# A change to a kernel

A Trainium2 kernel in Tile for eight cores. Each change is traced through the code before it is run; then its result is given, and at the end why.

## The inputs

From the reference program:

~~~python
kernel_name = 'mk_sandwich_d1_jaxref_r4_07a4d1'
~~~

The reference program's inputs, by name, type and shape, before any split over the cores:

~~~text
L0_attn_inputs: bfloat16 [4, 512, 1024]
L0_attn_conv_w: bfloat16 [3, 1024, 768]
L0_attn_conv_b: bfloat16 [768]
L0_attn_wq: bfloat16 [256, 16, 64]
L0_attn_bq: bfloat16 [16, 64]
L0_attn_wk: bfloat16 [256, 16, 64]
L0_attn_bk: bfloat16 [16, 64]
L0_attn_wv: bfloat16 [256, 16, 64]
L0_attn_bv: bfloat16 [16, 64]
L0_attn_wo: bfloat16 [16, 64, 256]
L0_attn_bo: bfloat16 [256]
L0_attn_proj_w: bfloat16 [256, 1024]
L0_attn_proj_b: bfloat16 [1024]
L0_ffn_A: bfloat16 [4, 16, 1024]
L0_ffn_B: bfloat16 [4, 1024, 16]
L0_ffn_Wr: bfloat16 [4, 1024]
~~~

## The kernel

This version passes the check below.

~~~python
import functools
import math
import ml_dtypes
import numpy as np
import concourse.bass as bass
from concourse import mybir
from concourse.libnrt import (
    PhysicalAddress,
    get_dma_mask_from_physical,
    logical_to_physical_core_id,
)
from concourse.masks import make_causal_mask, make_identity
BF = mybir.dt.bfloat16
H = mybir.dt.float16
F32 = mybir.dt.float32
ALU = mybir.AluOpType
ACT = mybir.ActivationFunctionType
AX = mybir.AxisListType
EPS = 1e-5
NODE = 128
CHIP = 8
def input_shard_spec():
    return {}
@functools.cache
def _route(phys, logical, node_id_4):
    base = logical - logical % CHIP
    pd = logical_to_physical_core_id(base, node_id_4, trn_type="TRN2")
    assert pd // CHIP == phys // CHIP
    mask = get_dma_mask_from_physical(phys, pd)
    pa = PhysicalAddress.from_phys(pd)
    return pa.rid, pa.pnc, mask, logical % CHIP
ORDER = """
17P 101D 104D 0P 18D 13P 1P 14A 2P 3P 19P 4P 20A 5P 6P 7P 35P 8P 28P 36P 29D 9P 10P 11P 32D 30A 15P 37P 38P 39P 33A 40P
41P 42P 43P 12A 44P 45P 16A 46P 62P 47D 75P 48P 76D 21P 49D 63P 79P 22D 50P 31S 25D 99P 23A 64P 65P 51D 66P 34S 67P 26A
80D 68P 69P 70P 100D 24S 71P 57P 72P 58D 73P 110P 27S 74D 113P 111D 59P 77P 60D 81P 118S 114D 78A 115D 52P 102P 82A 53D
83P 180P 87D 61S 181P 54P 182P 55D 183P 88A 184P 185P 84D 56S 186P 187P 188P 103D 85A 112D 90P 89S 107P 95D 116P 189P
117D 190P 86S 108D 96A 91D 191P 126P 192D 127P 92A 109D 97P 128D 119P 131P 98D 193P 120D 93P 194A 132P 121S 94D 197P
135D 195P 199P 198D 129P 196A 130P 200D 136A 203P 212P 134A 204D 205P 124G 133P 214P 125B 206D 138A 201P 139A 141D 137D
202A 207P 140A 208A 209P 143D 142D 163A 148D 147D 144D 210P 149D 150D 152A 145D 164G 151D 122P 146D 153A 211D 154A 123D
216P 215P 156D 155D 157D 213P 158D 161A 162G 218D 159P 105P 217A 160D 106D 165P 167P 221A 168D 166P 220D 169A 170A 219A
174D 222A 224D 175H 171D 223A 246A 225D 172H 226D 177G 227D 247G 231D 228D 176O 235A 230D 229D 232D 236A 233D 237A 234D
173O 238D 239D 240D 241D 244A 245G 242P 179O 243D 248P 249P 251D 250P 252A 253A 257D 254D 258H 178O 255H 260G 259O 256O
262O 261O
"""
class Plan:
    ENGINES = {"P": "PE", "A": "ACT", "D": "DVE", "G": "POOL", "O": "OUT", "S": "SP", "B": "BAR", "H": "HOP", "-": "-"}
    def __init__(self, slots, free):
        self.ops, self.slots, self.free = [], dict(slots), dict(free)
        self.acc, self.arrive = {}, {}
    def arrival(self, key, when):
        self.arrive[key] = when
    def op(self, dur, fn, r=(), w=(), cfg=0, skip=None):
        n = len(self.ops)
        r, w = ([k if isinstance(k, (str, Bank)) else id(k) for k in keys] for keys in (r, w))
        deps = {}
        ready = 0
        for key in (*r, *w):
            ready = max(ready, self.arrive.get(key, 0))
            hist = self.acc.setdefault(key, [])
            if isinstance(key, Bank):
                if hist:
                    deps[hist[-1]] = 1
            elif key in r:
                for m in hist:
                    deps[m] = 1
            if isinstance(key, Bank) or key in w:
                hist.append(n)
        self.ops.append(dict(dur=dur, fn=fn, deps=list(deps), ready=ready, cfg=cfg, skip=skip,
                             banks=[k for k in (*r, *w) if isinstance(k, Bank)]))
    def run(self, order):
        done = set()
        for word in order.split():
            i, e = int(word[:-1]), Plan.ENGINES[word[-1]]
            assert done.issuperset(self.ops[i]["deps"])
            done.add(i)
            self.ops[i]["fn"](e)
        assert len(done) == len(self.ops)
class Bank:
    def __init__(self, alloc, tag, shape, dt):
        self.alloc, self.tag, self.shape, self.dt, self.tile = alloc, tag, shape, dt, None
    def __getitem__(self, idx):
        if self.tile is None:
            self.tile = self.alloc(self.shape, self.dt, self.tag)
        return self.tile[idx]
def kernel(tc, ins, outs):
    nc = tc.nc
    v, s, g, pe, sp = nc.vector, nc.scalar, nc.gpsimd, nc.tensor, nc.sync
    x_in = ins["L0_attn_inputs"].rearrange("b s d -> (b s) d")
    out = outs[0].rearrange("b s d -> (b s) d").rearrange("(r t p) d -> t p r d", r=8, t=2)
    from contextlib import ExitStack
    with ExitStack() as st:
        wp = st.enter_context(tc.sbuf_pool(name="w", bufs=1))
        ap = st.enter_context(tc.sbuf_pool(name="a", bufs=2))
        sm = st.enter_context(tc.sbuf_pool(name="s", bufs=4))
        pp = st.enter_context(tc.psum_pool(name="p", bufs=1))
        def ps(shape, dt=F32, tag="m"):
            return pp.tile(shape, dt, name=tag, tag=tag, bufs=1 if tag in ("cv", "v") else 2)
        cw_d = ins["L0_attn_conv_w"].rearrange("t (k p) o -> p t k o", p=128)
        TAPS = (1, 2, 0)
        order = [(tap, k) for tap in TAPS for k in range(8)]
        cqk, cv_ = {}, {}
        qk_chunks, v_chunks = [], []
        for tap in TAPS:
            for k0, n in ((0, 3), (3, 3), (6, 2)) if tap == 1 else ((0, 4), (4, 4)):
                w = wp.tile([128, n, 512], BF, name=f"cqk{tap}_{k0}")
                qk_chunks.append((w, cw_d[:, tap, k0:k0 + n, 0:512]))
                for i in range(n):
                    cqk[tap, k0 + i] = w[:, i, :]
            w = wp.tile([128, 8, 256], BF, name=f"cv{tap}")
            v_chunks.append((w, cw_d[:, tap, :, 512:768]))
            for k in range(8):
                cv_[tap, k] = w[:, k, :]
        def cweight(c, tap, k, j):
            if c == 2:
                return cv_[tap, k][:, j * 128:(j + 1) * 128]
            return cqk[tap, k][:, (2 * c + j) * 128:(2 * c + j + 1) * 128]
        def load(pairs):
            for w, d in pairs:
                sp.dma_start(out=w[:], in_=d)
        s.dma_start(out=qk_chunks[0][0][:], in_=qk_chunks[0][1])
        s.preload_act_table_set("natural_log_exp_and_others")
        pid = sp.partition_id()
        par = pid % 2
        halo_row = (pid // 2) * 512 + 256 - par
        x_sb = []
        for t in range(2):
            xt = wp.tile([128, 1024], BF, name=f"x{t}")
            sp.dma_start(out=xt[:], in_=x_in[bass.ds(pid * 256 + t * 128, 128), :])
            x_sb.append(xt)
        load(qk_chunks[1:3])
        xh = wp.tile([1, 1024], BF, name="xh")
        sp.dma_start(out=xh[:], in_=x_in[bass.ds(halo_row, 1), :])
        msk_d = nc.inline_tensor(np.array([[0, 1], [1, 0]], dtype=ml_dtypes.bfloat16), name="halo_mask")
        hm = wp.tile([1, 2], BF, name="hm")
        sp.dma_start(out=hm[:], in_=msk_d[bass.ds(par, 1), :])
        load(qk_chunks[3:])
        AW = wp.tile([80, 1024], BF, name="AW")
        g.memset(AW[64:80, :], 0.0)
        AWr = wp.tile([128, 8, 80], BF, name="AWr")
        pwT = wp.tile([128, 8, 256], BF, name="pwT")
        Bn = wp.tile([128, 8, 4, 16], BF, name="Bn")
        bias_rows = wp.tile([32, 128], BF, name="bias_rows")
        pb = wp.tile([1, 1024], BF, name="pb")
        wq, wk, wv = (wp.tile([128, 2, 1024], BF, name=nm) for nm in ("wq", "wk", "wv"))
        load([(w, ins[f"L0_attn_{nm}"].rearrange("(k p) h e -> p k (h e)", p=128))
              for w, nm in ((wq, "wq"), (wk, "wk"), (wv, "wv"))])
        load(v_chunks)
        pw = wp.tile([128, 2, 1024], BF, name="pw")
        sp.dma_start(out=AW[0:64, :], in_=ins["L0_ffn_A"].rearrange("e r f -> (e r) f"))
        sp.dma_start(out=AW[64:68, :], in_=ins["L0_ffn_Wr"][:, :])
        sp.dma_start(out=pw[:], in_=ins["L0_attn_proj_w"].rearrange("(k p) d -> p k d", p=128))
        wo = wp.tile([128, 8, 256], BF, name="wo")
        sp.dma_start(
            out=wo[:],
            in_=ins["L0_attn_wo"].rearrange("h e w -> (h e) w").rearrange("(k p) w -> p k w", p=128),
        )
        sp.dma_start_transpose(out=AWr[:], in_=AW[:])
        sp.dma_start_transpose(out=pwT[:], in_=ins["L0_attn_proj_w"][:, :])
        warm = wp.tile([128, 512], BF, name="warm")
        v.memset(warm[:], 0.0)
        eps_t = wp.tile([128, 1], F32, name="eps_t")
        v.memset(eps_t[:], EPS)
        ln4_t = wp.tile([128, 1], F32, name="ln4_t")
        v.memset(ln4_t[:], math.log(4.0))
        ident = wp.tile([128, 128], BF, name="ident")
        make_identity(nc, ident[:])
        identh = wp.tile([128, 128], H, name="identh")
        g.tensor_copy(out=identh[:], in_=ident[:])
        g.dma_start(out=bias_rows[0:6, :], in_=ins["L0_attn_conv_b"].rearrange("(a p) -> a p", p=128))
        r0 = 6
        for nm in ("bq", "bv"):
            g.dma_start(
                out=bias_rows[r0:r0 + 8, :],
                in_=ins[f"L0_attn_{nm}"].rearrange("h e -> (h e)").rearrange("(a p) -> a p", p=128),
            )
            r0 += 8
        g.dma_start(out=bias_rows[22:24, :], in_=ins["L0_attn_bo"].rearrange("(a p) -> a p", p=128))
        g.dma_start(out=bias_rows[24:32, :], in_=ins["L0_attn_proj_b"].rearrange("(a p) -> a p", p=128))
        g.dma_start(out=pb[:], in_=ins["L0_attn_proj_b"].rearrange("(a p) -> a p", a=1))
        cmask = wp.tile([128, 128], F32, name="cmask")
        make_causal_mask(nc, cmask[:], mask_val=1e9)
        over = wp.tile([128, 128], BF, name="over")
        g.memset(over[:], 1.0 / 1024)
        row0 = wp.tile([128, 128], BF, name="row0")
        g.memset(row0[:], 0.0)
        g.memset(row0[0:1, :], 1.0)
        pbA = wp.tile([128, 68], H, name="pbA")
        pbc = wp.tile([128, 1024], H, name="pbc")
        g.memset(pbA[:], 0.0)
        g.memset(pbc[:], 0.0)
        low = wp.tile([128, 4, 4], F32, name="low")
        g.memset(low[:], 1.0)
        g.affine_select(out=low[:], in_=low[:], pattern=[[1, 4], [-1, 4]], compare_op=ALU.is_gt, fill=0.0, base=0,
                        channel_multiplier=0)
        def rstd_of(var_ap, p=128, scale=1.0):
            r = sm.tile([128, 1], F32, name="rstd", tag="rstd")
            ln = sm.tile([128, 1], F32, name="ln", tag="ln")
            s.activation(out=ln[:p], in_=var_ap, func=ACT.Ln, bias=eps_t[:p], scale=scale)
            s.activation(out=r[:p], in_=ln[:p], func=ACT.Exp, scale=-0.5)
            return r
        def stats(src, p=128):
            sts = sm.tile([128, 2, 6], F32, name="sts", tag="sts")
            for h in range(2):
                v.bn_stats(out=sts[:p, h, :], in_=src[h])
            mv = sm.tile([128, 2], F32, name="mv", tag="mv")
            v.bn_aggr(out=mv[:p], in_=sts[:p].rearrange("p a b -> p (a b)"))
            return mv
        xT = [wp.tile([128, 8, 130], H, name=f"xT{t}") for t in range(2)]
        cT = [[wp.tile([128, 2, 128], H, name=f"cT{t}_{c}") for c in range(3)] for t in range(2)]
        xr = [None] * 2
        vhs = []
        for t in range(2):
            vh = wp.tile([128, 16, 65], H, name=f"vh{t}")
            g.memset(vh[:, :, 64:65], 1.0)
            vhs.append(vh)
        AWT = wp.tile([128, 8, 69], H, name="AWT")
        g.memset(AWT[:, :, 68:69], 1.0)
        sts = [wp.tile([128, 2, 6], F32, name=f"xsts{t}") for t in range(2)]
        xn = [wp.tile([128, 1024], H, name=f"xn{t}") for t in range(2)]
        xmv = [wp.tile([128, 2], F32, name=f"xmv{t}") for t in range(2)]
        tps = [None] * 2
        wps = ps([128, 512])
        def warmup(n):
            for i in range(n):
                pe.matmul(wps[:], lhsT=warm[:, 0:128], rhs=warm[:], start=True, stop=True)
        def bn(t, h):
            v.bn_stats(out=sts[t][:, h, :], in_=x_sb[t][:, h * 512:(h + 1) * 512])
        def aggr(t):
            v.bn_aggr(out=xmv[t][:], in_=sts[t][:].rearrange("p a b -> p (a b)"))
            ln = wp.tile([128, 1], F32, name=f"xln{t}")
            xr[t] = wp.tile([128, 1], F32, name=f"xr{t}")
            s.activation(out=ln[:], in_=xmv[t][:, 1:2], func=ACT.Ln, bias=eps_t[:])
            s.activation(out=xr[t][:], in_=ln[:], func=ACT.Exp, scale=-0.5)
        def norm(t):
            v.tensor_scalar(out=xn[t][:], in0=x_sb[t][:], scalar1=xmv[t][:, 0:1], scalar2=xr[t][:], op0=ALU.subtract,
                            op1=ALU.mult)
            tps[t] = [ps([128, 4, 128], H, tag="sy"[t]) for _ in range(2)]
            for k in range(8):
                pe.transpose(tps[t][k // 4][:, k % 4, :], xn[t][:, k * 128:(k + 1) * 128], identh[:])
            s.copy(out=xT[t][:, 0:4, 1:129], in_=tps[t][0][:])
        def evac(t):
            v.tensor_copy(out=xT[t][:, 4:8, 1:129], in_=tps[t][1][:])
        def edge(src, dst, a, b):
            for h in range(2):
                v.tensor_copy(out=xT[dst][:, 4 * h:4 * h + 4, b:b + 1], in_=tps[src][h][:, :, a:a + 1])
        def conv_out(t, c, src):
            if c != 1:
                v.tensor_tensor(out=cT[t][c][:], in0=src, in1=cb[:, 2 * c:2 * c + 2].unsqueeze(2).to_broadcast([128, 2, 128]),
                                op=ALU.add)
            else:
                for j in range(2):
                    s.activation(out=cT[t][c][:, j, :], in_=src[:, j, :], func=ACT.Identity, bias=cb[:, 2 * c + j:2 * c + j + 1])
        c0 = [ps([128, 2, 128], tag=tag) for tag in ("cv", "v")]
        def conv0(lo, hi):
            for i in range(lo, hi):
                tap, k = order[i]
                for c in range(2):
                    for j in range(2):
                        pe.matmul(c0[c][:, j, :], lhsT=cweight(c, tap, k, j), rhs=xT[0][:, k, tap:tap + 128],
                                  start=i == 0 and j == 0, stop=i == 23, skip_group_check=True)
        recv = [[wp.tile([128, 8, 512], BF, name=f"recv{t}{n}") for n in range(2)] for t in range(2)]
        ccs = []
        def open_collective():
            ccs.append(st.enter_context(tc.collective(
                replica_groups=[list(range(8))], shared_outs=[r_[:] for pair in recv for r_ in pair], sems=8)))
        plan = Plan({"cv": 1, "v": 1, "s": 2, "m": 2, "y": 2, "S": 4},
                    {"PE": 16300, "ACT": 16500, "DVE": 16400, "POOL": 12000, "SP": 28000})
        op = plan.op
        PE, DV, AC, PL = (lambda n: {"PE": n}), (lambda n: {"DVE": n}), (lambda n: {"ACT": n}), (lambda n: {"POOL": n})
        def SP_(ns):
            return {"SP": ns}
        BY_DMA = [(0, 0), (0, 1), (0, 2), (0, 3), (0, "o", 0), (0, "o", 1), (1, 0), (1, 1)]
        def bank(tag, shape, dt=F32):
            return Bank(ps, tag, shape, dt)
        def salloc(shape, dt, tag):
            return ap.tile(shape, dt, name=tag, tag=tag, bufs=4)
        def copy(e, **kw):
            (s.copy if e == "ACT" else v.tensor_copy)(**kw)
        def sb(name, shape, dt=F32):
            return wp.tile(shape, dt, name=name)
        def conv(t, c, tag):
            cp = bank(tag, [128, 2, 128])
            for j in range(2):
                for q in range(6):
                    def mm(e, j=j, q=q):
                        for i in range(4 * q, 4 * q + 4):
                            tap, k = order[i]
                            pe.matmul(cp[:, j, :], lhsT=cweight(c, tap, k, j), rhs=xT[t][:, k, tap:tap + 128],
                                      start=i == 0, stop=i == 23)
                    op(PE(264), mm, r=(f"cw{c}{order[4 * q][0]}",), w=(cp,))
            def out_(e):
                if e == "DVE":
                    v.tensor_tensor(out=cT[t][c][:], in0=cp[:], op=ALU.add,
                                    in1=cb[:, 2 * c:2 * c + 2].unsqueeze(2).to_broadcast([128, 2, 128]))
                else:
                    for j in range(2):
                        s.activation(out=cT[t][c][:, j, :], in_=cp[:, j, :], func=ACT.Identity,
                                     bias=cb[:, 2 * c + j:2 * c + j + 1])
            op({"DVE": 335, "ACT": 502}, out_, r=(cp,), w=(f"cT{t}{c}",))
        heads = [[8 * (u // 2) + 2 * i + u % 2 for i in range(4)] for u in range(4)]
        qh = [sb(f"qh{t}", [128, 8, 128], H) for t in range(2)]
        kh = [sb(f"kh{t}", [128, 8, 128], H) for t in range(2)]
        o_ = [sb(f"o{t}", [128, 16, 64], H) for t in range(2)]
        oT = [sb(f"oT{t}", [128, 8, 128], H) for t in range(2)]
        def qk(t):
            for hh in range(2):
                for c, w in ((0, wq), (1, wk)):
                    pt = bank("m", [128, 4, 128])
                    hs = slice(4 * hh, 4 * hh + 4)
                    def mm(e, c=c, w=w, pt=pt, hh=hh):
                        for j in range(4):
                            h = 4 * hh + j
                            for k in range(2):
                                pe.matmul(pt[:, j, :], lhsT=w[:, k, h * 128:(h + 1) * 128], rhs=cT[t][c][:, k, :],
                                          start=k == 0, stop=k == 1)
                    op(PE(528), mm, r=(f"cT{t}{c}", ("wq", "wk")[c]), w=(pt,))
                    if c == 0:
                        def qout(e, pt=pt, hs=hs):
                            if e == "DVE":
                                v.scalar_tensor_tensor(out=qh[t][:, hs, :], in0=pt[:], scalar=-0.125, op0=ALU.mult, op1=ALU.add,
                                                       in1=bq8[:, hs].unsqueeze(2).to_broadcast([128, 4, 128]))
                            else:
                                for j in range(4):
                                    s.activation(out=qh[t][:, hs.start + j, :], in_=pt[:, j, :], func=ACT.Identity, scale=-0.125,
                                                 bias=bq8[:, hs.start + j:hs.start + j + 1])
                        op({"DVE": 602, "ACT": 1004}, qout, r=(pt,), w=(f"q{t}{hh}",))
                    else:
                        op({"ACT": 478, "DVE": 598}, lambda e, pt=pt, hs=hs: copy(e, out=kh[t][:, hs, :], in_=pt[:]),
                           r=(pt,), w=(f"k{t}{hh}",))
        def vproj(t):
            for n in range(2):
                pt = bank("v", [128, 8, 64])
                def mm(e, n=n, pt=pt):
                    for k in range(2):
                        pe.matmul(pt[:], lhsT=cT[t][2][:, k, :], rhs=wv[:, k, n * 512:(n + 1) * 512], start=k == 0, stop=k == 1)
                op(PE(528), mm, r=(f"cT{t}2", "wv"), w=(pt,))
                op({"ACT": 478, "DVE": 598}, lambda e, n=n, pt=pt: copy(e, out=vhs[t][:, 8 * n:8 * n + 8, 0:64], in_=pt[:]),
                   r=(pt,), w=(f"vh{t}{n}",))
        PT = {}
        def softmax(t, gq):
            sps = [bank("s", [128, 4, 128]) for _ in range(2)]
            def mm(e):
                for i in range(4):
                    for p in range(2):
                        rows, h = slice(64 * p, 64 * p + 64), heads[2 * gq + p][i]
                        pe.matmul(sps[p][:, i, :], lhsT=qh[t][rows, h // 2, :], rhs=kh[t][rows, h // 2, :], start=True, stop=True)
            op(PE(264), mm, r=(f"q{t}{gq}", f"k{t}{gq}"), w=sps, cfg=1)
            for p in range(2):
                softmax_unit(t, 2 * gq + p, sps[p])
        def softmax_unit(t, u, sp_):
            S, P = Bank(salloc, "S", [128, 4, 128], F32), sb(f"P{t}{u}", [128, 4, 128], H)
            mn = sb(f"mn{t}{u}", [128, 4])
            def rowmin(e):
                for i in range(4):
                    v.tensor_tensor_reduce(out=S[:, i, :], in0=sp_[:, i, :], in1=cmask[:], scale=1.0, scalar=3e38,
                                           op0=ALU.add, op1=ALU.min, accum_out=mn[:, i:i + 1])
            op(DV(832), rowmin, r=(sp_,), w=(S, mn))
            def expo(e):
                for i in range(4):
                    s.activation(out=P[:, i, :], in_=S[:, i, :], func=ACT.Exp, scale=-1.0, bias=mn[:, i:i + 1])
            op(AC(1172), expo, r=(S, mn), w=(P,))
            PT[t, u] = sb(f"PT{t}{u}", [128, 4, 128], H)
            if (t, u) in BY_DMA:
                op(SP_(1200), lambda e: sp.dma_start_transpose(out=PT[t, u][:], in_=P[:].rearrange("p a b -> p (a b)")), r=(P, "xbar"),
                   w=(PT[t, u], f"xp{t}{u}"))
                return
            tp = bank("m", [128, 4, 128], H)
            def trans(e):
                for i in range(4):
                    pe.transpose(tp[:, i, :], P[:, i, :], identh[:])
            op(PE(264), trans, r=(P,), w=(tp,))
            op({"ACT": 478, "DVE": 331}, lambda e: copy(e, out=PT[t, u][:], in_=tp[:]), r=(tp,), w=(PT[t, u],))
        def pv(t, u):
            po = bank("v" if t == 0 else "m", [128, 4, 65])
            def mm(e):
                for i, h in enumerate(heads[u]):
                    pe.matmul(po[:, i, :], lhsT=PT[t, u][:, i, :], rhs=vhs[t][:, h, :], start=True, stop=True)
            op(PE(134), mm, r=(PT[t, u], f"vh{t}{u // 2}"), w=(po,))
            rs = sb(f"rs{t}{u}", [128, 4])
            h0 = 8 * (u // 2) + u % 2
            def norm_(e):
                v.reciprocal(out=rs[:].unsqueeze(2), in_=po[:, :, 64:65])
                v.tensor_tensor(out=o_[t][:, h0:h0 + 7:2, :], in0=po[:, :, 0:64],
                                in1=rs[:].unsqueeze(2).to_broadcast([128, 4, 64]), op=ALU.mult)
            op(DV(552), norm_, r=(po,), w=(f"o{t}{u}",))
        def otrans(t, gq):
            if (t, "o", gq) in BY_DMA:
                op(SP_(1200), lambda e: sp.dma_start_transpose(out=oT[t][:, 4 * gq:4 * gq + 4, :], in_=o_[t][
                    :, 8 * gq:8 * gq + 8, :].rearrange("p a b -> p (a b)")), r=(f"o{t}{2 * gq}", f"o{t}{2 * gq + 1}"),
                   w=(f"oT{t}{gq}", f"xo{t}{gq}"))
                return
            tp = bank("v" if t == 0 else "m", [128, 4, 128], H)
            def mm(e):
                for i in range(4):
                    h = 8 * gq + 2 * i
                    pe.transpose(tp[:, i, :], o_[t][:, h:h + 2, :].rearrange("p a b -> p (a b)"), identh[:])
            op(PE(264), mm, r=(f"o{t}{2 * gq}", f"o{t}{2 * gq + 1}"), w=(tp,))
            op({"ACT": 478, "DVE": 331}, lambda e: copy(e, out=oT[t][:, 4 * gq:4 * gq + 4, :], in_=tp[:]), r=(tp,),
               w=(f"oT{t}{gq}",))
        BT = sb("BT", [128, 1024], H)
        Ghi, Glo = sb("Ghi", [128, 64], H), sb("Glo", [128, 64], BF)
        mgTs = [sb(f"mgT{t}", [128, 128], H) for t in range(2)]
        mgs = [sb(f"mg{t}", [128, 128], H) for t in range(2)]
        Bc = sb("Bc", [128, 8, 128], H)
        g.memset(Bc[:, :, 64:128], 0.0)
        for z in (Ghi, Glo):
            g.memset(z[64:128, :], 0.0)
        for z in mgs:
            g.memset(z[:, 64:128], 0.0)
        mX = [sb(f"mX{t}", [128, 68]) for t in range(2)]
        pwc = sb("pwc", [128, 2, 1024], H)
        PA = sb("PA", [128, 2, 68], H)
        bo2 = sb("bo2", [128, 2])
        junk = [sb(f"junk{i}", [128, 512], BF) for i in range(2)]
        def prep_a():
            ap_ = bank("y", [128, 68])
            def mm(e):
                for k in range(8):
                    pe.matmul(ap_[:], lhsT=over[:], rhs=AWr[:, k, 0:68], start=k == 0, stop=k == 7)
            op(PE(280), mm, r=("AWr",), w=(ap_,))
            op(DV(680), lambda e: v.tensor_tensor(out=AWT[:, :, 0:68], in0=AWr[:, :, 0:68], op=ALU.subtract,
                                                  in1=ap_[:].unsqueeze(1).to_broadcast([128, 8, 68])),
               r=(ap_, "AWr"), w=("AWT",))
        def prep_x(t):
            xs = sb(f"xs{t}", [128, 1])
            xp = bank("y", [128, 68])
            op(DV(75), lambda e: v.reciprocal(out=xs[:], in_=xr[t][:]), w=(xs,))
            def mm(e):
                for k in range(8):
                    pe.matmul(xp[:], lhsT=xT[t][:, k, 1:129], rhs=AWT[:, k, 0:68], start=k == 0, stop=k == 7)
            op(PE(280), mm, r=("AWT",), w=(xp,))
            op(DV(200), lambda e: v.tensor_scalar(out=mX[t][:], in0=xp[:], scalar1=xs[:], scalar2=None, op0=ALU.mult),
               r=(xp, xs), w=(mX[t],))
        def prep_p():
            pap = bank("y", [1, 69])
            pbm = sb("pbm", [1, 1])
            def mm(e):
                for k in range(8):
                    pe.matmul(pap[:], lhsT=pbT[:, k:k + 1], rhs=AWT[:, k, :], start=k == 0, stop=k == 7)
            op(PE(280), mm, r=("AWT",), w=(pap,), cfg=3)
            def cp(e):
                v.tensor_copy(out=pbA[0:1, :], in_=pap[:, 0:68])
                v.tensor_scalar(out=pbm[:], in0=pap[:, 68:69], scalar1=1.0 / 1024, scalar2=None, op0=ALU.mult)
            op(DV(205), cp, r=(pap,), w=(pbA, pbm))
            op(DV(396), lambda e: v.tensor_scalar(out=pbc[0:1, :], in0=pb[:], scalar1=pbm[:], scalar2=None, op0=ALU.subtract),
               r=(pbm,), w=(pbc,))
        def prep_b():
            bm, gp = bank("y", [128, 64]), bank("y", [64, 64])
            def load_b(e):
                for i in range(4):
                    sp.dma_start(out=Bn[:, :, i], in_=ins["L0_ffn_B"][i].rearrange("(j p) r -> p j r", p=128))
            op(SP_(1520), load_b, w=("Bn",))
            def mean(e):
                for j in range(8):
                    pe.matmul(bm[:], lhsT=over[:], rhs=Bn[:, j].rearrange("p e r -> p (e r)"), start=j == 0, stop=j == 7)
            op(PE(270), mean, r=("Bn",), w=(bm,))
            op(DV(602), lambda e: v.tensor_tensor(out=Bc[:, :, 0:64], in0=Bn[:].rearrange("p j e r -> p j (e r)"), op=ALU.subtract,
                                                  in1=bm[:].unsqueeze(1).to_broadcast([128, 8, 64])), r=(bm, "Bn"), w=(Bc,))
            op(SP_(1200), lambda e: sp.dma_start_transpose(out=BT[:].rearrange("r (j p) -> r j p", j=8),
                                                           in_=Bc[:].rearrange("p j c -> p (j c)")), r=(Bc,), w=(BT, "xB"))
            def mm(e):
                for j in range(8):
                    pe.matmul(gp[:], lhsT=Bc[:, j, 0:64], rhs=Bc[:, j, 0:64], start=j == 0, stop=j == 7)
            op(PE(280), mm, r=(Bc,), w=(gp,), cfg=4)
            def parts(e):
                v.tensor_copy(out=Ghi[0:64, :], in_=gp[:])
                v.tensor_tensor(out=Glo[0:64, :], in0=gp[:], in1=Ghi[0:64, :], op=ALU.subtract)
            op(DV(400), parts, r=(gp,), w=(Ghi, Glo))
        def prep_w(w):
            pp_ = bank("y", [128, 69])
            pmean = sb(f"pmean{w}", [128, 1])
            def mm(e):
                for k in range(8):
                    pe.matmul(pp_[:], lhsT=pwT[:, k, w * 128:(w + 1) * 128], rhs=AWT[:, k, :], start=k == 0, stop=k == 7)
            op(PE(285), mm, r=("pwT", "AWT"), w=(pp_,))
            def cp(e):
                v.tensor_scalar(out=pmean[:], in0=pp_[:, 68:69], scalar1=1.0 / 1024, scalar2=None, op0=ALU.mult)
                v.tensor_copy(out=PA[:, w, :], in_=pp_[:, 0:68])
            op(DV(210), cp, r=(pp_,), w=(pmean, f"PA{w}"))
            op(DV(396), lambda e: v.tensor_scalar(
                out=pwc[:, w, :], in0=pw[:, w, :], scalar1=pmean[:], scalar2=None, op0=ALU.subtract), r=(pmean,), w=(f"pwc{w}",))
        def prep_o():
            b2 = bank("y", [128, 2])
            def mm(e):
                for w in range(2):
                    for k in range(8):
                        pe.matmul(b2[:, w:w + 1], lhsT=wo[:, k, w * 128:(w + 1) * 128], rhs=bvb[:, k:k + 1], start=k == 0,
                                  stop=k == 7)
            op(PE(376), mm, r=("wo",), w=(b2,))
            op(DV(71), lambda e: v.tensor_tensor(out=bo2[:], in0=b2[:], in1=bo, op=ALU.add), r=(b2,), w=(bo2,))
        def rest(t):
            sm_tag, y_tag = ("v", "cv")[t], "ys"[t]
            def small(name, n=1):
                return sb(f"{name}{t}", [128, n])
            o2 = sb(f"o2{t}", [128, 2, 128], H)
            o2p = bank(sm_tag, [128, 2, 128])
            for gq in range(2):
                def mm(e, gq=gq):
                    for w in range(2):
                        for k in range(4 * gq, 4 * gq + 4):
                            pe.matmul(o2p[:, w, :], lhsT=wo[:, k, w * 128:(w + 1) * 128], rhs=oT[t][:, k, :],
                                      start=k == 0 and w == 0, stop=k == 7, skip_group_check=True)
                op(PE(528), mm, r=(f"oT{t}{gq}", "wo"), w=(o2p,))
            op(DV(335), lambda e: v.tensor_tensor(out=o2[:], in0=o2p[:], in1=bo2[:].unsqueeze(2).to_broadcast([128, 2, 128]),
                                                  op=ALU.add), r=(o2p, bo2), w=(o2,))
            yp = [bank(y_tag, [128, 512]) for _ in range(2)]
            mp = bank(sm_tag, [128, 68])
            for n in range(2):
                cs = slice(n * 512, (n + 1) * 512)
                op(PE(264), lambda e, n=n, cs=cs: pe.matmul(yp[n][:], lhsT=row0[:], rhs=pbc[:, cs], start=True, stop=False),
                   r=(pbc,), w=(yp[n],))
                def mm(e, n=n, cs=cs):
                    for k in range(2):
                        pe.matmul(yp[n][:], lhsT=o2[:, k, :], rhs=pwc[:, k, cs], start=False, stop=k == 1)
                op(PE(528), mm, r=(o2, "pwc0", "pwc1"), w=(yp[n],))
            def mmp(e):
                pe.matmul(mp[:], lhsT=row0[:], rhs=pbA[:], start=True, stop=False)
                for k in range(2):
                    pe.matmul(mp[:], lhsT=o2[:, k, :], rhs=PA[:, k, :], start=False, stop=k == 1)
            op(PE(125), mmp, r=(o2, "PA0", "PA1", pbA), w=(mp,))
            sq, c2, sqe, r, ln, vy = small("sq", 2), small("c2", 2), small("sqe"), small("r"), small("ln"), small("vy")
            for n in range(2):
                m = 1 - n
                op(AC(571), lambda e, n=n: s.activation(out=junk[0][:], in_=yp[n][:], func=ACT.Square, scale=1.0 / 32,
                                                        accum_out=sq[:, n:n + 1]), r=(yp[n],), w=(f"sq{t}{n}",))
                op(DV(625), lambda e, n=n, m=m: v.tensor_tensor_reduce(
                    out=junk[1][:], in0=yp[m][:], in1=x_sb[t][:, m * 512:(m + 1) * 512], scale=2.0 / 1024,
                    scalar=0.0 if n == 0 else c2[:, 0:1], op0=ALU.mult, op1=ALU.add, accum_out=c2[:, n:n + 1]),
                   r=(yp[m],) if n == 0 else (yp[m], f"c2{t}0"), w=(f"c2{t}{n}",))
            op(AC(188), lambda e: s.activation(out=sqe[:], in_=sq[:, 0:1], func=ACT.Identity, bias=eps_t[:]), r=(f"sq{t}0",), w=(sqe,))
            op(AC(188), lambda e: s.activation(out=ln[:], in_=sq[:, 1:2], func=ACT.Ln, bias=sqe[:]), r=(f"sq{t}1", sqe), w=(ln,))
            op(AC(94), lambda e: s.activation(out=r[:], in_=ln[:], func=ACT.Exp, scale=-0.5), r=(ln,), w=(r,))
            op(DV(71), lambda e: v.tensor_tensor(out=vy[:], in0=sq[:, 0:1], in1=sq[:, 1:2], op=ALU.add),
               r=(f"sq{t}0", f"sq{t}1"), w=(vy,))
            m2, t1, v1, nmx, d = small("m2", 68), small("t1"), small("v1"), small("nmx"), small("d", 4)
            op(DV(130), lambda e: v.scalar_tensor_tensor(out=t1[:], in0=vy[:], scalar=r[:], in1=c2[:, 1:2], op0=ALU.mult,
                                                         op1=ALU.add), r=(vy, r, f"c2{t}1"), w=(t1,))
            op(DV(200), lambda e: v.scalar_tensor_tensor(out=m2[:], in0=mp[:], scalar=r[:], in1=mX[t][:], op0=ALU.mult,
                                                         op1=ALU.add), r=(mp, r, mX[t]), w=(m2,))
            op(DV(130), lambda e: v.scalar_tensor_tensor(out=v1[:], in0=t1[:], scalar=r[:], in1=xmv[t][:, 1:2], op0=ALU.mult,
                                                         op1=ALU.add), r=(t1, r), w=(v1,))
            op(DV(73), lambda e: v.tensor_reduce(out=nmx[:], in_=m2[:, 64:68], axis=AX.X, op=ALU.max, negate=True),
               r=(m2,), w=(nmx,))
            op(DV(131), lambda e: v.tensor_scalar(out=d[:], in0=m2[:, 64:68], scalar1=nmx[:], scalar2=0.25, op0=ALU.add,
                                                  op1=ALU.mult), r=(m2, nmx), w=(d,))
            lg = m2[:, 64:68]
            lj = lg.unsqueeze(1).to_broadcast([128, 4, 4])
            le = lg.unsqueeze(2).to_broadcast([128, 4, 4])
            gt, eq, el, gr = (sb(f"{nm_}{t}", [128, 4, 4]) for nm_ in ("gt", "eq", "el", "gr"))
            rank = small("rank", 4)
            op(DV(85), lambda e: v.tensor_tensor(out=eq[:], in0=lj, in1=le, op=ALU.is_equal), r=(m2,), w=(eq,))
            op(DV(85), lambda e: v.tensor_tensor(out=gt[:], in0=lj, in1=le, op=ALU.is_gt), r=(m2,), w=(gt,))
            op(DV(85), lambda e: v.tensor_tensor(out=el[:], in0=eq[:], in1=low[:], op=ALU.mult), r=(eq,), w=(el,))
            op(DV(85), lambda e: v.tensor_tensor(out=gr[:], in0=gt[:], in1=el[:], op=ALU.add), r=(gt, el), w=(gr,))
            op(DV(85), lambda e: v.reduce_sum(out=rank[:], in_=gr[:], axis=AX.X), r=(gr,), w=(rank,))
            ln1, r4, ex, m4 = small("ln1"), small("r4"), small("ex", 4), small("m4", 64)
            op(AC(188), lambda e: s.activation(out=ln1[:], in_=v1[:], func=ACT.Ln, bias=eps_t[:]), r=(v1,), w=(ln1,))
            op(AC(188), lambda e: s.activation(out=r4[:], in_=ln1[:], func=ACT.Exp, scale=-0.5, bias=ln4_t[:]), r=(ln1,), w=(r4,))
            op(AC(190), lambda e: s.activation(out=ex[:], in_=d[:], func=ACT.Exp, scale=r4[:]), r=(d, r4), w=(ex,))
            op(DV(163), lambda e: v.tensor_scalar(out=m4[:], in0=m2[:, 0:64], scalar1=r4[:], scalar2=None, op0=ALU.mult),
               r=(m2, r4), w=(m4,))
            gs, ge, rg = small("gs"), small("ge", 4), small("rg")
            mg = mgs[t]
            op(DV(73), lambda e: v.scalar_tensor_tensor(out=ge[:], in0=rank[:], scalar=1.5, in1=ex[:], op0=ALU.is_lt, op1=ALU.mult,
                                                        accum_out=gs[:]), r=(rank, ex), w=(ge, gs))
            op(DV(75), lambda e: v.reciprocal(out=rg[:], in_=gs[:]), r=(gs,), w=(rg,))
            op(DV(196), lambda e: v.scalar_tensor_tensor(
                out=mg[:, 0:64].rearrange("p (e r) -> p e r", e=4), in0=m4[:].rearrange("p (e r) -> p e r", e=4), scalar=rg[:],
                in1=ge[:].unsqueeze(2).to_broadcast([128, 4, 16]), op0=ALU.mult, op1=ALU.mult), r=(m4, rg, ge), w=(mg,))
            mtp = bank(sm_tag, [128, 128], H)
            mgT = mgTs[t]
            op(PE(80), lambda e: pe.transpose(mtp[:], mg[:], identh[:]), r=(mg,), w=(mtp,))
            op({"ACT": 158, "DVE": 131}, lambda e: copy(e, out=mgT[:], in_=mtp[:]), r=(mtp,), w=(mgT,))
            x1 = sb(f"x1{t}", [128, 1024], H)
            yr = sb(f"yr{t}", [128, 2, 512], H)
            for n in range(2):
                cs = slice(n * 512, (n + 1) * 512)
                def scaled(e, n=n, cs=cs):
                    if e == "ACT":
                        s.activation(out=yr[:, n, :], in_=yp[n][:], func=ACT.Copy, scale=r[:])
                    else:
                        v.scalar_tensor_tensor(out=x1[:, cs], in0=yp[n][:], scalar=r[:], in1=x_sb[t][:, cs], op0=ALU.mult,
                                               op1=ALU.add)
                def added(e, n=n, cs=cs):
                    if e != "-":
                        g.tensor_tensor(out=x1[:, cs], in0=yr[:, n, :], in1=x_sb[t][:, cs], op=ALU.add)
                op({"ACT": 571, "DVE": 663}, scaled, r=(yp[n], r), w=(f"yr{t}{n}",))
                op(PL(1110), added, r=(f"yr{t}{n}",), w=(f"x1{t}{n}",), skip="DVE")
            qp = bank(sm_tag, [128, 64])
            dp = [bank(y_tag, [128, 512]) for _ in range(2)]
            def mq(e):
                pe.matmul(qp[:], lhsT=mgT[:], rhs=Ghi[:], start=True, stop=False)
                pe.matmul(qp[:], lhsT=mgT[:], rhs=Glo[:], start=False, stop=True)
            op(PE(80), mq, r=(mgT, Ghi, Glo), w=(qp,))
            for n in range(2):
                op(PE(264), lambda e, n=n: pe.matmul(dp[n][:], lhsT=mgT[:], rhs=BT[:, n * 512:(n + 1) * 512], start=True, stop=True),
                   r=(mgT, BT), w=(dp[n],))
            vd, ln2, rd = small("vd"), small("ln2"), small("rd")
            junk3 = sb(f"junk3{t}", [128, 64], BF)
            op(DV(143), lambda e: v.tensor_tensor_reduce(out=junk3[:], in0=qp[:], in1=mg[:, 0:64],
                                                         scale=1.0 / 1024, scalar=0.0, op0=ALU.mult, op1=ALU.add, accum_out=vd[:]),
               r=(qp, mg), w=(vd,))
            op(AC(188), lambda e: s.activation(out=ln2[:], in_=vd[:], func=ACT.Ln, bias=eps_t[:]), r=(vd,), w=(ln2,))
            op(AC(94), lambda e: s.activation(out=rd[:], in_=ln2[:], func=ACT.Exp, scale=-0.5), r=(ln2,), w=(rd,))
            for n in range(2):
                cs = slice(n * 512, (n + 1) * 512)
                def final(e, n=n, cs=cs):
                    v.scalar_tensor_tensor(
                        out=recv[t][n][:, 0], in0=dp[n][:], scalar=rd[:], in1=x1[:, cs], op0=ALU.mult, op1=ALU.add)
                    halves[t].append(n)
                op(DV(663), final, r=(dp[n], rd, f"x1{t}{n}", "open"), w=(f"fin{t}{n}",))
                op({"HOP": 100}, lambda e: None, r=(f"fin{t}{n}", "bar"), w=(f"hop{t}{n}",))
                op({"OUT": 364}, lambda e, n=n: own(t, n), r=(f"fin{t}{n}",))
            op(PL(300), lambda e: send(t), r=(f"fin{t}0", f"fin{t}1", "open"), w=(f"sent{t}",))
            for n in range(2):
                op({"OUT": 2548}, lambda e, n=n: others(t, n), r=(f"hop{t}{n}", f"sent{t}"))
        halves = [[], []]
        sent = []
        def send(t):
            first, cc = not sent, ccs[0]
            sent.append(t)
            pieces = [(n, q) for n in halves[t] for q in range(2)]
            for arm in tc.SwitchCoreId([mybir.EngineType.Pool], n=4 * NODE):
                rid, pnc, mask, rank_ = _route(arm.pa.phys, arm.logical, arm.node_id_4)
                if rank_:
                    for n, q in pieces:
                        c = slice(q * 256, (q + 1) * 256)
                        cc.remote_dma(recv[t][n][:, rank_, c], recv[t][n][:, 0, c], pid=pnc, routing_id=rid,
                                      remote_sem=cc.sems[4 * t + 2 * n + q], dma_engine_mask=mask)
                else:
                    if first:
                        cc.wait_entry_barrier(synchronizes=[r_[:, 1:8] for r_ in recv[t]])
                    total = 0
                    for c in range(1, 8):
                        pc = logical_to_physical_core_id(arm.logical + c, arm.node_id_4, trn_type="TRN2")
                        total += bin(_route(pc, arm.logical + c, arm.node_id_4)[2]).count("1")
                    for n, q in pieces:
                        cc.wait_inc(cc.sems[4 * t + 2 * n + q], total, acquire=[recv[t][n][:, 1:8, q * 256:(q + 1) * 256]])
        def own(t, n):
            sp.dma_start(out=out[t][:, 0, n * 512:(n + 1) * 512], in_=recv[t][n][:, 0], cond=pid == 0)
        def others(t, n):
            for q in range(2):
                c = n * 512 + q * 256
                sp.dma_start(out=out[t][:, 1:8, c:c + 256], in_=recv[t][n][:, 1:8, q * 256:(q + 1) * 256], cond=pid == 0)
        with tc.manual_schedule(engines={mybir.EngineType.PE, mybir.EngineType.Activation, mybir.EngineType.DVE}):
            warmup(17)
            bn(0, 0)
            bn(0, 1)
            aggr(0)
            bn(1, 0)
            norm(0)
            bn(1, 1)
            evac(0)
            warmup(3)
            aggr(1)
            conv0(0, 4)
            norm(1)
            edge(0, 1, 127, 0)
            conv0(4, 8)
            evac(1)
            edge(1, 0, 0, 129)
            hmv = stats([xh[:, 0:512], xh[:, 512:1024]], p=1)
            r = rstd_of(hmv[:1, 1:2], p=1)
            xhn = wp.tile([1, 1024], H, name="xhn")
            v.tensor_scalar(out=xhn[:], in0=xh[:], scalar1=hmv[:1, 0:1], scalar2=r[:1], op0=ALU.subtract, op1=ALU.mult)
            conv0(8, 16)
            hp = ps([128, 8, 2])
            for k in range(8):
                pe.matmul(hp[:, k, :], lhsT=xhn[:, k * 128:(k + 1) * 128], rhs=hm[:], start=True, stop=True)
            v.tensor_copy(out=xT[0][:, :, 0:1], in_=hp[:, :, 0:1])
            v.tensor_copy(out=xT[1][:, :, 129:130], in_=hp[:, :, 1:2])
            bp = ps([128, 32], BF)
            pe.transpose(bp[:], bias_rows[:], ident[:32, :32])
            biasT = wp.tile([128, 32], F32, name="biasT")
            v.tensor_copy(out=biasT[:], in_=bp[:])
            biasB = wp.tile([128, 32], BF, name="biasB")
            v.tensor_copy(out=biasB[:], in_=bp[:])
            cb, bvb, bo, pbT = biasT[:, 0:6], biasB[:, 14:22], biasT[:, 22:24], biasB[:, 24:32]
            bq8 = wp.tile([128, 8], F32, name="bq8")
            v.tensor_scalar(out=bq8[:], in0=biasT[:, 6:14], scalar1=-0.125, scalar2=None, op0=ALU.mult)
            conv0(16, 24)
            for c in range(2):
                conv_out(0, c, c0[c][:])
        for key, when in (("cv1", 19900), ("cv2", 21500), ("cv0", 23000)):
            plan.arrival("cw2" + key[2], when)
        for key, when in (("wq", 15000), ("wk", 16600), ("wv", 18200), ("AWr", 28000), ("pw", 25200), ("pwT", 31000), ("wo", 28000)):
            plan.arrival(key, when)
        conv(1, 0, "cv")
        qk(0)
        softmax(0, 0)
        softmax(0, 1)
        conv(0, 2, "v")
        vproj(0)
        for u in range(4):
            pv(0, u)
            if u % 2:
                otrans(0, u // 2)
        conv(1, 1, "cv")
        qk(1)
        softmax(1, 0)
        softmax(1, 1)
        prep_a()
        prep_x(0)
        prep_x(1)
        prep_p()
        prep_w(0)
        prep_w(1)
        prep_o()
        prep_b()
        op(PL(300), lambda e: open_collective(), w=("open",),
           r=("AWr", "pwT", "xB", *(f"xo{b[0]}{b[2]}" if len(b) == 3 else f"xp{b[0]}{b[1]}" for b in BY_DMA)))
        op({"BAR": 3000}, lambda e: None, r=("open",), w=("bar",))
        rest(0)
        conv(1, 2, "cv")
        vproj(1)
        for u in range(4):
            pv(1, u)
            if u % 2:
                otrans(1, u // 2)
        rest(1)
        with tc.manual_schedule(engines={mybir.EngineType.PE, mybir.EngineType.Activation, mybir.EngineType.DVE, mybir.EngineType.SP,
                                        mybir.EngineType.Pool}):
            plan.run(ORDER)
~~~

## The check

Each version is built for the chip and then run in the instruction-level simulator with its race detector on. The run must end, and the outputs must be finite and agree with the reference within bounds. A version can fail by a data race, a semaphore race, a deadlock, NaN or inf, wrong values, a read of memory that it has not written, or a refusal by the build. The simulator fills memory that was never written with NaN and refuses most reads of bytes that still belong to an earlier tile. Tile gives a tile its slot at its first write; tiles of one tag take their slots in the order in which the code first writes them, while other ready work may be reordered; a deadlock over slots is found when the kernel is built.

## Change 1, to the kernel above

~~~diff
--- before.py
+++ after.py
@@ -20,11 +20,11 @@
 NODE = 128
 CHIP = 8
 def input_shard_spec():
-    return {}
+    return {"L0_attn_inputs": (("core_a", "core_b"), "hbm", None)}
 @functools.cache
-def _route(phys, logical, node_id_4):
-    base = logical - logical % CHIP
-    pd = logical_to_physical_core_id(base, node_id_4, trn_type="TRN2")
+def _route(phys, logical, node_id_4, to=0):
+    target = logical - logical % CHIP + to
+    pd = logical_to_physical_core_id(target, node_id_4, trn_type="TRN2")
     assert pd // CHIP == phys // CHIP
     mask = get_dma_mask_from_physical(phys, pd)
     pa = PhysicalAddress.from_phys(pd)
@@ -101,7 +101,7 @@
         cqk, cv_ = {}, {}
         qk_chunks, v_chunks = [], []
         for tap in TAPS:
-            for k0, n in ((0, 3), (3, 3), (6, 2)) if tap == 1 else ((0, 4), (4, 4)):
+            for k0, n in ((0, 2), (2, 3), (5, 3)) if tap == 1 else ((0, 4), (4, 4)):
                 w = wp.tile([128, n, 512], BF, name=f"cqk{tap}_{k0}")
                 qk_chunks.append((w, cw_d[:, tap, k0:k0 + n, 0:512]))
                 for i in range(n):
@@ -117,19 +117,17 @@
         def load(pairs):
             for w, d in pairs:
                 sp.dma_start(out=w[:], in_=d)
-        s.dma_start(out=qk_chunks[0][0][:], in_=qk_chunks[0][1])
         s.preload_act_table_set("natural_log_exp_and_others")
+        xhn = wp.tile([1, 1024], H, name="xhn")
+        halo = ExitStack()
+        hc = halo.enter_context(tc.collective(replica_groups=[list(range(8))], shared_outs=[xhn[:]], sems=2))
+        x_sb = [wp.tile([128, 1024], BF, name=f"x{t}") for t in range(2)]
+        sp.dma_start(out=x_sb[0][:], in_=x_in[0:128, :])
+        load(qk_chunks[0:1])
+        sp.dma_start(out=x_sb[1][:], in_=x_in[128:256, :])
+        load(qk_chunks[1:3])
         pid = sp.partition_id()
         par = pid % 2
-        halo_row = (pid // 2) * 512 + 256 - par
-        x_sb = []
-        for t in range(2):
-            xt = wp.tile([128, 1024], BF, name=f"x{t}")
-            sp.dma_start(out=xt[:], in_=x_in[bass.ds(pid * 256 + t * 128, 128), :])
-            x_sb.append(xt)
-        load(qk_chunks[1:3])
-        xh = wp.tile([1, 1024], BF, name="xh")
-        sp.dma_start(out=xh[:], in_=x_in[bass.ds(halo_row, 1), :])
         msk_d = nc.inline_tensor(np.array([[0, 1], [1, 0]], dtype=ml_dtypes.bfloat16), name="halo_mask")
         hm = wp.tile([1, 2], BF, name="hm")
         sp.dma_start(out=hm[:], in_=msk_d[bass.ds(par, 1), :])
@@ -154,8 +152,6 @@
             out=wo[:],
             in_=ins["L0_attn_wo"].rearrange("h e w -> (h e) w").rearrange("(k p) w -> p k w", p=128),
         )
-        sp.dma_start_transpose(out=AWr[:], in_=AW[:])
-        sp.dma_start_transpose(out=pwT[:], in_=ins["L0_attn_proj_w"][:, :])
         warm = wp.tile([128, 512], BF, name="warm")
         v.memset(warm[:], 0.0)
         eps_t = wp.tile([128, 1], F32, name="eps_t")
@@ -192,19 +188,6 @@
         g.memset(low[:], 1.0)
         g.affine_select(out=low[:], in_=low[:], pattern=[[1, 4], [-1, 4]], compare_op=ALU.is_gt, fill=0.0, base=0,
                         channel_multiplier=0)
-        def rstd_of(var_ap, p=128, scale=1.0):
-            r = sm.tile([128, 1], F32, name="rstd", tag="rstd")
-            ln = sm.tile([128, 1], F32, name="ln", tag="ln")
-            s.activation(out=ln[:p], in_=var_ap, func=ACT.Ln, bias=eps_t[:p], scale=scale)
-            s.activation(out=r[:p], in_=ln[:p], func=ACT.Exp, scale=-0.5)
-            return r
-        def stats(src, p=128):
-            sts = sm.tile([128, 2, 6], F32, name="sts", tag="sts")
-            for h in range(2):
-                v.bn_stats(out=sts[:p, h, :], in_=src[h])
-            mv = sm.tile([128, 2], F32, name="mv", tag="mv")
-            v.bn_aggr(out=mv[:p], in_=sts[:p].rearrange("p a b -> p (a b)"))
-            return mv
         xT = [wp.tile([128, 8, 130], H, name=f"xT{t}") for t in range(2)]
         cT = [[wp.tile([128, 2, 128], H, name=f"cT{t}_{c}") for c in range(3)] for t in range(2)]
         xr = [None] * 2
@@ -643,7 +626,7 @@
                 c = n * 512 + q * 256
                 sp.dma_start(out=out[t][:, 1:8, c:c + 256], in_=recv[t][n][:, 1:8, q * 256:(q + 1) * 256], cond=pid == 0)
         with tc.manual_schedule(engines={mybir.EngineType.PE, mybir.EngineType.Activation, mybir.EngineType.DVE}):
-            warmup(17)
+            warmup(13)
             bn(0, 0)
             bn(0, 1)
             aggr(0)
@@ -659,10 +642,17 @@
             conv0(4, 8)
             evac(1)
             edge(1, 0, 0, 129)
-            hmv = stats([xh[:, 0:512], xh[:, 512:1024]], p=1)
-            r = rstd_of(hmv[:1, 1:2], p=1)
-            xhn = wp.tile([1, 1024], H, name="xhn")
-            v.tensor_scalar(out=xhn[:], in0=xh[:], scalar1=hmv[:1, 0:1], scalar2=r[:1], op0=ALU.subtract, op1=ALU.mult)
+            for arm in tc.SwitchCoreId([mybir.EngineType.Pool], n=4 * NODE):
+                mine = arm.logical % CHIP
+                rid, pnc, mask, _ = _route(arm.pa.phys, arm.logical, arm.node_id_4, mine ^ 1)
+                hc.remote_dma(xhn[:], xn[0][0:1, :] if mine % 2 else xn[1][127:128, :], remote_sem=hc.sems[0], pid=pnc,
+                              routing_id=rid, dma_engine_mask=mask)
+                other = arm.logical - mine + (mine ^ 1)
+                po = logical_to_physical_core_id(other, arm.node_id_4, trn_type="TRN2")
+                hc.wait_inc(hc.sems[0], bin(_route(po, other, arm.node_id_4, mine)[2]).count("1"), acquire=[xhn[:]])
+            hc.remote_sem_update_broadcast(hc.sems[1])
+            hc.wait_inc(hc.sems[1], 16, block_collective=True)
+            halo.close()
             conv0(8, 16)
             hp = ps([128, 8, 2])
             for k in range(8):
@@ -681,6 +671,8 @@
             conv0(16, 24)
             for c in range(2):
                 conv_out(0, c, c0[c][:])
+        sp.dma_start_transpose(out=AWr[:], in_=AW[:])
+        sp.dma_start_transpose(out=pwT[:], in_=ins["L0_attn_proj_w"][:, :])
         for key, when in (("cv1", 19900), ("cv2", 21500), ("cv0", 23000)):
             plan.arrival("cw2" + key[2], when)
         for key, when in (("wq", 15000), ("wk", 16600), ("wv", 18200), ("AWr", 28000), ("pw", 25200), ("pwT", 31000), ("wo", 28000)):
~~~

### Trace

1. The hunks, in order.
- `input_shard_spec` shards `L0_attn_inputs` over core axes; `_route` gains `to=0`.
- Tap-1 weight chunks go from 3+3+2 to 2+3+3.
- The ACT-queue load of chunk 0, the dynamic x loads and `xh` go. `xhn` (1x1024 fp16) is created early as the shared output of a collective `hc` with two semaphores; x loads become `x_in[0:128]` and `x_in[128:256]`.
- The two SP transposes into `AWr` and `pwT` leave the prologue.
- `rstd_of` and `stats` go.
- `warmup(17)` becomes `warmup(13)`.
- The local halo normalisation becomes a pairwise remote exchange, a semaphore broadcast and `halo.close()`.
- The transposes return after the first manual block.

2. Sharding. The old rows were `pid * 256 + t * 128`, 128 of them, so each core owns 256 rows; the old `halo_row` uses `(pid // 2) * 512`, so a sequence is 512 rows and a pair of cores shares it. The spec splits the first dimension over `core_a` and `core_b` and the second over `hbm`. With 4 sequences and 2 halves, each core receives 1x256x1024, and `"(b s) d"` gives 256 rows. Static rows 0:128 and 128:256 fit. Does the shard order match `pid`? `hbm` must be the low bit. The skill page on the architecture says that NC0 and NC1 share one HBM stack, NC2 and NC3 the next, which agrees with that reading. The mesh definition itself is not printed, so a remainder of doubt stays.

3. `_route`. The old call omits `to`, so `target = logical - logical % 8 + 0`: `send` is unchanged. Its fourth value is still `logical % CHIP`, so `if rank_:` keeps its meaning.

4. Chunks. `(0,2),(2,3),(5,3)` cover k = 0,1; 2,3,4; 5,6,7. First trip: `cqk[1,0]` is index 0 of a 2-wide tile. Last: `cqk[1,7]` is index 2 of `cqk1_5`. There are still three tap-1 chunks, then two each for taps 2 and 0, seven in all. Loads are `[0:1]`, `[1:3]` and `[3:]`: each chunk once, including chunk 0, whose ACT load was removed. Total bytes are the same: 8 slices of 512 bf16.

5. Removed names. `halo_row` and `xh` have no remaining reader. `stats` and `rstd_of` were called only for the halo. Pool `sm` is left without tiles; `sm_tag` in `rest` is a different name. `par` still feeds `hm`, and `pid` still feeds `own` and `others`. Both are defined before use. Space shrinks by `xh` and the `sm` tiles; `xhn` merely moves.

6. Which row is sent? Old even core 0: `halo_row = 256`, the first row of core 1. Now core 1 (`mine % 2` = 1) sends `xn[0][0:1, :]` to `1 ^ 1 = 0`: its row 0, global 256. Old odd core 1: `halo_row = 255`. Now core 0 sends `xn[1][127:128, :]`, its local row 255. Core 7 sends row 0 to core 6, old row 3*512+256 = 1792 = 7*256. Correct.
The values are already normalised by `norm`, with the same `EPS` and fp16 output as the removed code. The destination is partition 0 and the source may be partition 127; this is a DMA, so no lane rule binds it. Both sides are fp16, so no cast arises.
`hm` is unchanged: core 0 selects [0,1], filling column 129 of `xT[1]`; core 1 selects [1,0], filling column 0 of `xT[0]`.

7. Is `xn` written before the send? `norm(0)` and `norm(1)` precede the block in code, both on DVE, and the reads are traced by Tile. `xn[t]` has no later writer, so a send still reading the source is not overwritten.

8. Count on `hc.sems[0]`. Core 0 sends with the mask of `_route(phys0, 0, node, 1)`. Core 1 waits with `other = 1 - 1 + 0 = 0` and `_route(po, 0, node, 1)`: the same function, arguments and mask. Core 6 to 7 is likewise symmetric. One sender reaches each core and the wait asks for that sender's bit count, the convention of `total += bin(...).count("1")` in `send`. No other increment targets this semaphore.

9. Can the sender write before the peer is ready? No `wait_entry_barrier` is called for `hc`. In `send` only the rank-0 arm, which issues no `remote_dma`, calls it; the seven senders issue theirs without an explicit wait. That arrangement is consistent with a send that itself waits for entry, and here every core sends. The builder's code for it is not printed. Within this kernel, `xhn` is a single-use tile with no previous owner and no local writer, so an early landing overwrites nothing live of this kernel.

10. Exit handshake. Eight cores broadcast on `hc.sems[1]`, each then waiting for 16. Two increments from each of eight cores would make 16; the amount per broadcast is not printed. A larger total could let a core pass early, a smaller one would hang. The count cannot be confirmed or refuted from printed lines; with eight members an even split is consistent. Each core's broadcast follows its wait on `sems[0]` in code, so with that order kept the full count says that every halo has landed.

11. Cycle through Pool? Pool is not in the first `manual_schedule` set, so Tile orders it. The arm needs `xn[0]` and `xn[1]`, which need DVE, ACT and x loads, none of which wait on the halo. `identh`, made on Pool, comes earlier in code and feeds the transposes of `norm`, while the data inputs of `xn` need nothing from Pool. PE runs `conv0(8, 16)` and then `hp`, which waits for `xhn`. No core's send depends on its own receive: `remote_dma` precedes `wait_inc` in each arm. Pairwise there is no circular wait.

12. Does `hp` read delivered bytes? `xhn` was declared in `shared_outs`, and `acquire=[xhn[:]]` is on the wait before `halo.close()`. The PE reads are traced after it. So the read is ordered behind arrival, and it is not the unwritten memory that a missing acquire would leave.

13. Transposes. The skill page on hangs warns that crossbar transposes in flight with remote writes, semaphore-only ones included, can hang the DMA rings. Both prologue transposes now follow `halo.close()` in code, after `block_collective=True`. Tile also serialises transposes against some of the remote writes. Both come from SP, so there is one stream. The later collective opens after `"AWr"`, `"pwT"`, `"xB"` and the other transposes' readers, through the unchanged plan. So the two uses of the crossbar stay apart from the two collectives.

14. Do readers of `AWr` and `pwT` still follow? They are all in the second manual block, traced after the transposes. The writers of `AW` (both SP loads and the Pool memset of rows 64:80) are still earlier. `pwT` reads DRAM. The plan's `AWr` arrival is only a number; `run` uses the explicit order, and the operation list is unchanged, so its assertion still holds.

15. Nested collectives? `halo.close()` runs before `open_collective`, so `hc` and `ccs[0]` are not open together. Any reuse of semaphore numbers falls behind the handshake of step 10.

16. Warmup. `warmup(13)` only writes `wps` with zeros; nothing reads it.

17. Weighing. No definite fault follows from the printed lines. The riskiest new access is the remote write into `xhn`, closed by `acquire=[xhn[:]]` with a matching mask count. The remaining doubts are the constant 16 with the unprinted broadcast amount, where a hang would be the first failure, and the mesh order. The forecast is a pass.

Verdict before the run: it passes the check (chance of passing: 71 in 100).

### Result

The version passed the check.

## Why change 1 passed

A near version failed with a data race:

~~~text
   bass_rust.RaceCondition: Serialization hazard on a cycle of cores: each core sends the next a remote DMA, all can be in flight at once, and on each core one crossbar transpose can be in flight together with the DMA that arrives and the one it sends.
   core 0 > core 1: I-119 (complete once core 1's semaphore $255 >= 14); core 1's transpose I-158 (complete once core 1's semaphore $125 >= 48)
   core 1 > core 0: I-119 (complete once core 0's semaphore $255 >= 14); core 0's transpose I-158 (complete once core 0's semaphore $125 >= 48)
~~~

From that version to this one:

~~~diff
--- before.py
+++ after.py
@@ -153,6 +153,4 @@
             in_=ins["L0_attn_wo"].rearrange("h e w -> (h e) w").rearrange("(k p) w -> p k w", p=128),
         )
-        sp.dma_start_transpose(out=AWr[:], in_=AW[:])
-        sp.dma_start_transpose(out=pwT[:], in_=ins["L0_attn_proj_w"][:, :])
         warm = wp.tile([128, 512], BF, name="warm")
         v.memset(warm[:], 0.0)
@@ -674,4 +672,6 @@
             for c in range(2):
                 conv_out(0, c, c0[c][:])
+        sp.dma_start_transpose(out=AWr[:], in_=AW[:])
+        sp.dma_start_transpose(out=pwT[:], in_=ins["L0_attn_proj_w"][:, :])
         for key, when in (("cv1", 19900), ("cv2", 21500), ("cv0", 23000)):
             plan.arrival("cw2" + key[2], when)
~~~

The place most likely to break is the pair of crossbar transposes beside the new halo exchange. Cores 0 and 1 each send the other a row by `hc.remote_dma`, which is a cycle of cores. The skill page on hangs says that such a cycle, with one transpose in flight on each core beside the arriving and departing writes, can hang every DMA ring.

The near version kept `sp.dma_start_transpose(out=AWr[:], ...)` and the `pwT` transpose in the prologue, traced before the row sends, and the detector named a cycle between these cores: `core 0 > core 1` and `core 1 > core 0`, with remote DMA `I-119` and transpose `I-158` on each; `I-119`, numbered before `I-158`, is likely the ready signal of `hc`, opened ahead of the transposes, and not a row. I-158 is likely one of those two transposes, since moving them is the whole difference between the versions. The message calls it a serialization hazard; the skill page describes a hard DMA hang.

In the passing version both transposes stand after `halo.close()`. Before that, `hc.wait_inc(hc.sems[1], 16, block_collective=True)` runs as a Pool wait, and the code writes each core's broadcast after its halo send and the count declared for its own halo. `ORDER` puts the opening of the later collective (`124G`) after every plan operation that reads `"AWr"` or `"pwT"` and after the transposes that write `"xB"` and the `xp` and `xo` keys.

The halo itself holds because `acquire=[xhn[:]]` makes the later `hp` reads wait for the count, which uses the sender's own mask.

On a chip. No chip run of this version is shown, and a pass in the simulator leaves that open.

The trace in hindsight. Step 13 decided it: it names the transpose hazard and the move behind `halo.close()`. Its sentence on the later collective is wrong in part: `op` records only writers of such keys, so `"AWr"` and `"pwT"`, which no plan operation writes, add no dependency, and `"xB"` stands for the transpose that writes it; for the readers of the first two only `ORDER` gives the place.

Step 11 rests on a reason that is true of the code order but decides nothing: "`remote_dma` precedes `wait_inc` in each arm". The `sems[0]` wait itself only declares a count and holds no engine; no halo send depends on it, so the absence of a cycle stands.

Step 10 left the 16 open. An amount of 2 per sender on every receiver's semaphore fits the pass for this signal: 8 x 2 = 16. Its "each core's broadcast follows its wait" treats the same declaration as a wait; the printed lines do not show what holds the broadcast back.

Steps 2, 9 and 10 rested on unprinted mesh order, entry code and broadcast amount; the pass settles these for the simulator.

To carry over. When a change adds remote sends between cores that can form a cycle, check every crossbar transpose on those cores, and that none can be in flight together with both the remote DMA that arrives there and the one that its core sends.
